# A change to a kernel

A Trainium2 kernel in Tile for eight cores. Each change is traced through the code before it is run; then its result is given, and at the end why.

## The inputs

From the reference program:

~~~python
kernel_name = 'mk_adj_preln_d2_adj_r2_8fb99b'
~~~

The reference program's inputs, by name, type and shape, before any split over the cores:

~~~text
x: bfloat16 [2048, 256]
adj: bfloat16 [2048, 2048]
L0_gnn_W_sa: bfloat16 [256, 256]
L0_gnn_a_sa: bfloat16 [1, 512]
L0_gnn_W_gcnb: bfloat16 [256, 256]
L0_gnn_b_gcnb: bfloat16 [256]
L0_gnn_Wa: bfloat16 [1, 512]
L0_gnn_ba: bfloat16 [1]
L0_gnn_Wb: bfloat16 [1, 512]
L0_gnn_bb: bfloat16 [1]
L1_gnn_weight: bfloat16 [256, 256]
L1_gnn_bias: bfloat16 [256]
L1_gnn_node_w: bfloat16 [256, 1]
L1_gnn_edge_w: bfloat16 [256, 256]
~~~

## The kernel

This version passes the check below.

~~~python
from concourse import mybir
from concourse.masks import make_identity
A = mybir.AluOpType
F = mybir.ActivationFunctionType
E = mybir.EngineType
f32 = mybir.dt.float32
bf = mybir.dt.bfloat16
X = mybir.AxisListType.X
NEG = -9000000000000000.0
def input_shard_spec():
    eight = ("core_a", "core_b", "hbm")
    return {"x": (eight, None), "adj": (eight, None)}
def kernel(tc, ins, outs):
    with tc.manual_schedule(engines={E.PE, E.DVE, E.Activation, E.Pool, E.SP}):
        emit(tc, ins, outs)
def emit(tc, ins, outs):
    nc = tc.nc
    out = outs[0]
    V, S, G, T = nc.vector, nc.scalar, nc.gpsimd, nc.tensor
    sp, ac = nc.sync, nc.scalar
    with tc.sbuf_pool(name="sb", bufs=1) as sb, tc.sbuf_pool(name="wk", bufs=2) as wk, tc.psum_pool(
        name="ps", bufs=1
    ) as ps:
        def bank(b, shape, dt, name):
            return ps.tile(list(shape), dt, name=name, offset=2048 * b)
        def late(dma, after):
            tc.add_manual_dep(
                dma.ins,
                after.ins.name,
                mybir.DependencyInfo(mybir.DependencyClass.Sync, mybir.DependencyReason.DATA),
                reason="keep the DMA engines free for the exchange",
            )
        sra = sb.tile([128, 8, 2], f32, name="sra")
        h0a = [sb.tile([128, 8, 256], bf, name=f"h0a{t}") for t in range(2)]
        hwa = sb.tile([128, 8, 516], bf, name="hwa")
        kTa = [sb.tile([128, 8, 256], bf, name=f"kTa{t}") for t in range(2)]
        supa = [sb.tile([128, 8, 129], f32, name=f"supa{t}") for t in range(2)]
        oa = [sb.tile([128, 8, 256], bf, name=f"oa{t}") for t in range(2)]
        xb = sb.tile([128, 2, 256], bf, name="xb")
        sp.dma_start(out=xb[:], in_=ins["x"][:, :].rearrange("(t p) d -> p t d", p=128))
        Wsa = sb.tile([128, 2, 256], bf, name="Wsa")
        sp.dma_start(out=Wsa[:], in_=ins["L0_gnn_W_sa"][:, :].rearrange("(k p) h -> p k h", p=128))
        rowA = sb.tile([4, 128], bf, name="rowA")
        sp.dma_start(out=rowA[:], in_=ins["L0_gnn_a_sa"][:, :].rearrange("o (r c) -> (o r) c", c=128))
        adj = sb.tile([128, 2, 2048], bf, name="adj")
        adjv = ins["adj"][:, :].rearrange("(t p) j -> p t j", p=128)
        for h in range(2):
            sp.dma_start(out=adj[:, :, h * 1024 : h * 1024 + 1024], in_=adjv[:, :, h * 1024 : h * 1024 + 1024])
        rowB = sb.tile([10, 128], bf, name="rowB")
        sp.dma_start(out=rowB[0:4, :], in_=ins["L0_gnn_Wa"][:, :].rearrange("o (r c) -> (o r) c", c=128))
        sp.dma_start(out=rowB[4:8, :], in_=ins["L0_gnn_Wb"][:, :].rearrange("o (r c) -> (o r) c", c=128))
        sp.dma_start(out=rowB[8:10, :], in_=ins["L1_gnn_node_w"][:, :].rearrange("(r c) o -> (r o) c", c=128))
        brow = sb.tile([1, 258], bf, name="brow")
        sp.dma_start(out=brow[:, 0:256], in_=ins["L0_gnn_b_gcnb"][:].unsqueeze(0))
        sp.dma_start(out=brow[:, 256:257], in_=ins["L0_gnn_ba"][:].unsqueeze(0))
        sp.dma_start(out=brow[:, 257:258], in_=ins["L0_gnn_bb"][:].unsqueeze(0))
        half = sb.tile([128, 2], f32, name="half")
        V.memset(half[:], -0.5)
        ones = sb.tile([128, 128], bf, name="ones")
        V.memset(ones[:], 1.0)
        onesf = sb.tile([128, 128], f32, name="onesf")
        V.memset(onesf[:], 1.0)
        tbl = sb.tile([128, 2], f32, name="tbl")
        S.activation(tbl[:], half[:], F.Exp)
        idn = sb.tile([128, 128], bf, name="idn")
        make_identity(nc, idn[:])
        cc_ctx = tc.collective(
            replica_groups=[list(range(8))],
            shared_outs=[t[:] for t in (sra, *h0a, hwa, *kTa, *supa, *oa)],
            sems=10,
        )
        with cc_ctx as cc:
            def bcast(i, dst, src):
                inc = cc.remote_dma_broadcast_einops(dst, src, remote_sem=cc.sems[i], repeat="R p f -> S p R f")
                cc.wait_inc(cc.sems[i], inc, acquire=[dst])
                return cc.last_trigger
            def spin(dst, n):
                for _ in range(n):
                    T.matmul(dst, lhsT=ones[:], rhs=ones[:, 0:1].to_broadcast([128, 512]), start=True, stop=True)
            warm = bank(0, [128, 512], f32, "warm")
            spin(warm[:], 6)
            st = sb.tile([128, 2, 6], f32, name="st")
            mv = sb.tile([128, 2, 2], f32, name="mv")
            ve = sb.tile([128, 2], f32, name="ve")
            r0 = sb.tile([128, 2], f32, name="r0")
            for t in range(2):
                V.bn_stats(st[:, t], xb[:, t])
            for t in range(2):
                V.bn_aggr(mv[:, t], st[:, t])
            V.tensor_scalar(ve[:], mv[:, :, 1], 1e-5, None, A.add)
            G.tensor_tensor(r0[:], ve[:], half[:], A.pow)
            hc = sb.tile([128, 2, 256], f32, name="hc")
            h0 = sb.tile([128, 2, 256], bf, name="h0")
            for t in range(2):
                V.tensor_scalar(hc[:, t], xb[:, t], mv[:, t, 0:1], 0.0, A.subtract, A.max)
            ctp = bank(2, [128, 4], bf, "ctp")
            T.transpose(ctp[:], rowA[:], idn[0:4, 0:4])
            colA = sb.tile([128, 4], bf, name="colA")
            S.copy(colA[:], ctp[:])
            wtp = bank(1, [128, 2, 256], bf, "wtp")
            for hk in range(2):
                for dk in range(2):
                    T.transpose(wtp[:, hk, dk * 128 : dk * 128 + 128], Wsa[:, dk, hk * 128 : hk * 128 + 128], idn[:])
            WsT = sb.tile([128, 2, 256], bf, name="WsT")
            S.copy(WsT[:], wtp[:])
            spin(warm[:], 1)
            wrp = bank(3, [128, 256], f32, "wrp")
            for hk in range(2):
                T.matmul(
                    wrp[:],
                    lhsT=colA[:, 2 + hk : 3 + hk].to_broadcast([128, 128]),
                    rhs=WsT[:, hk],
                    start=hk == 0,
                    stop=hk == 1,
                )
            wlp = bank(6, [128, 2], f32, "wlp")
            for dk in range(2):
                for hk in range(2):
                    T.matmul(
                        wlp[:, dk : dk + 1],
                        lhsT=WsT[:, hk, dk * 128 : dk * 128 + 128],
                        rhs=colA[:, hk : hk + 1],
                        start=hk == 0,
                        stop=hk == 1,
                    )
            adjT = sb.tile([128, 16, 256], bf, name="adjT")
            adp = []
            def adj_tr(q):
                adp.append(bank((4, 1, 6, 7)[q], [128, 4, 256], bf, f"adp{q}"))
                for jj in range(4):
                    J = 2 * (4 * (q // 2) + jj) + q % 2
                    for t in range(2):
                        T.transpose(adp[q][:, jj, t * 128 : t * 128 + 128], adj[:, t, J * 128 : J * 128 + 128], idn[:])
            S.activation(h0[:, 0], hc[:, 0], F.Copy, scale=r0[:, 0:1])
            V.tensor_scalar(h0[:, 1], hc[:, 1], r0[:, 1:2], None, A.mult)
            raw = sb.tile([128, 2], f32, name="raw")
            srm = sb.tile([128, 2], f32, name="srm")
            for t in range(2):
                junk = wk.tile([128, 256], f32, name="junk")
                V.tensor_tensor_reduce(junk[:], hc[:, t], wrp[:], 1.0, 0.0, A.mult, A.add, raw[:, t : t + 1])
            whi = sb.tile([128, 2], bf, name="whi")
            V.tensor_copy(whi[:], wlp[:])
            V.tensor_tensor(srm[:], raw[:], r0[:], A.mult)
            wlo = sb.tile([128, 2], bf, name="wlo")
            V.tensor_tensor(wlo[:], wlp[:], whi[:], A.subtract)
            bcast(0, sra[:], srm[:])
            for t in range(2):
                bcast(1 + t, h0a[t][:], h0[:, t])
            htp = bank(2, [128, 2, 256], bf, "htp")
            for t in (1, 0):
                for k in range(2):
                    T.transpose(htp[:, k, t * 128 : t * 128 + 128], h0[:, t, k * 128 : k * 128 + 128], idn[:])
            hT = sb.tile([128, 2, 256], bf, name="hT")
            S.copy(hT[:], htp[:])
            adj_tr(0)
            slp = bank(5, [128, 256], f32, "slp")
            n = 0
            for k in range(2):
                for w in (whi, wlo):
                    T.matmul(slp[:], lhsT=w[:, k : k + 1].to_broadcast([128, 128]), rhs=hT[:, k], start=n == 0, stop=n == 3)
                    n += 1
            bjo = sb.tile([128, 2], f32, name="bjo")
            S.activation(bjo[:], srm[:], F.Exp, scale=-0.01)
            slb = sb.tile([128, 256], f32, name="slb")
            S.copy(slb[:], slp[:])
            V.tensor_copy(adjT[:, 0:4], adp[0][:])
            adj_tr(1)
            hwp = bank(3, [128, 2, 256], f32, "hwp")
            for t in range(2):
                for k in range(2):
                    T.matmul(hwp[:, t], lhsT=hT[:, k, t * 128 : t * 128 + 128], rhs=Wsa[:, k], start=k == 0, stop=k == 1)
            slc = bank(0, [128, 2], f32, "slc")
            for t in range(2):
                n = 0
                for k in range(2):
                    for w in (whi, wlo):
                        T.matmul(
                            slc[:, t : t + 1],
                            lhsT=hT[:, k, t * 128 : t * 128 + 128],
                            rhs=w[:, k : k + 1],
                            start=n == 0,
                            stop=n == 3,
                        )
                        n += 1
            adj_tr(2)
            hw = sb.tile([128, 2, 258], bf, name="hw")
            for c in range(2):
                G.tensor_copy(hw[:, :, 256 + c], bjo[:])
            S.copy(adjT[:, 4:8], adp[1][:])
            for t in range(2):
                mark = S.activation(hw[:, t, 0:256], hwp[:, t], F.Copy, scale=bjo[:, t : t + 1])
            epb = sb.tile([128, 2], f32, name="epb")
            S.activation(epb[:], slc[:], F.Exp, scale=0.01)
            hwv = hwa[:].rearrange("p r (t f) -> p r t f", t=2)
            Wgx = sb.tile([128, 2, 258], bf, name="Wgx")
            late(sp.dma_start(out=Wgx[:, :, 0:256], in_=ins["L0_gnn_W_gcnb"][:, :].rearrange("(k p) h -> p k h", p=128)), mark)
            Ew = sb.tile([128, 2, 256], bf, name="Ew")
            sp.dma_start(out=Ew[:], in_=ins["L1_gnn_edge_w"][:, :].rearrange("(k p) h -> p k h", p=128))
            Wt = sb.tile([128, 2, 256], bf, name="Wt")
            sp.dma_start(out=Wt[:], in_=ins["L1_gnn_weight"][:, :].rearrange("(k p) h -> p k h", p=128))
            biasb = sb.tile([128, 256], bf, name="biasb")
            sp.dma_start(out=biasb[:], in_=ins["L1_gnn_bias"][:].partition_broadcast(128))
            ET = sb.tile([128, 16, 256], bf, name="ET")
            BIG = 1.0e9
            nms, zts = [], []
            def nm_g(g):
                nm = wk.tile([128, 4, 256], bf, name="nm")
                V.tensor_scalar(nm[:], adjT[:, g * 4 : g * 4 + 4], 0.0, BIG, A.is_equal, A.mult)
                nms.append(nm)
                zts.append(wk.tile([128, 4, 256], f32, name="zt", bufs=3))
            def sr_col(g, jj):
                return sra[:, 4 * (g // 2) + jj, g % 2 : g % 2 + 1]
            def z_g(g, lo, hi):
                for jj in range(lo, hi):
                    V.scalar_tensor_tensor(zts[g][:, jj], slb[:], sr_col(g, jj), nms[g][:, jj], A.add, A.max)
            zps = {}
            def z_pool_a(g, jj):
                zps[g] = wk.tile([128, 256], f32, name="zp")
                G.tensor_scalar(zps[g][:], slb[:], sr_col(g, jj), 0.0, A.add, A.max)
            def z_pool_b(g, jj):
                G.tensor_tensor(zts[g][:, jj], zps[g][:], nms[g][:, jj], A.add)
            def exp_g(g):
                S.activation(ET[:, g * 4 : g * 4 + 4], zts[g][:], F.Exp, scale=-0.99)
            agg = bank(0, [128, 512], f32, "agg")
            def t_mm(g):
                t = g % 2
                for rr in range(4):
                    r = 4 * (g // 2) + rr
                    for k in range(2):
                        T.matmul(
                            agg[:, k * 256 : k * 256 + 256],
                            lhsT=h0a[t][:, r, k * 128 : k * 128 + 128],
                            rhs=adjT[:, g * 4 + rr],
                            start=g == 0 and rr == 0 and k == 0,
                            stop=g == 3 and rr == 3 and k == 1,
                        )
            ctb = bank(2, [128, 10], bf, "ctb")
            nm_g(0)
            z_pool_a(1, 3)
            bcast(3, hwa[:], hw[:].rearrange("p t f -> p (t f)"))
            z_g(0, 0, 4)
            t_mm(0)
            adj_tr(3)
            nm_g(1)
            z_pool_b(1, 3)
            z_pool_a(2, 3)
            exp_g(0)
            z_g(1, 0, 3)
            t_mm(1)
            S.copy(adjT[:, 8:12], adp[2][:])
            V.tensor_copy(adjT[:, 12:16], adp[3][:])
            nm_g(2)
            z_pool_b(2, 3)
            z_pool_a(3, 3)
            exp_g(1)
            z_g(2, 0, 3)
            t_mm(2)
            nm_g(3)
            z_pool_b(3, 3)
            exp_g(2)
            z_g(3, 0, 3)
            t_mm(3)
            V.tensor_scalar(epb[:], epb[:], 1e-5, None, A.mult)
            T.transpose(ctb[:], rowB[:], idn[0:10, 0:10])
            TT = sb.tile([128, 2, 256], bf, name="TT")
            S.copy(TT[:], agg[:].rearrange("p (k i) -> p k i", k=2))
            exp_g(3)
            colB = sb.tile([128, 10], bf, name="colB")
            V.tensor_copy(colB[:], ctb[:])
            for k in range(2):
                V.tensor_copy(Wgx[:, k, 256:258], colB[:, k : 5 + k : 4])
            nmask = sb.tile([128, 2, 2048], bf, name="nmask")
            V.tensor_scalar(nmask[:, 0], adj[:, 0], 0.0, NEG, A.is_le, A.mult)
            xh = sb.tile([128, 2, 256], f32, name="xh")
            V.tensor_scalar(xh[:], xb[:], 0.5, None, A.add)
            xa = [bank((1, 4)[t], [128, 257], f32, f"xa{t}") for t in range(2)]
            def u_mm(ti, lo, hi):
                for Q in range(lo, hi):
                    q = Q // 4
                    r, tj = 4 * (q // 2) + Q % 4, q % 2
                    T.matmul(
                        xa[ti][:],
                        lhsT=ET[:, Q, ti * 128 : ti * 128 + 128],
                        rhs=hwv[:, r, tj, 0:257],
                        start=Q == 0,
                        stop=Q == 15,
                    )
            atts, xbss, cas = [], [], []
            def xb_mm(t):
                xbp = bank(2 + t, [128, 258], f32, f"xbp{t}")
                for k in range(2):
                    T.matmul(xbp[:], lhsT=TT[:, k, t * 128 : t * 128 + 128], rhs=Wgx[:, k], start=k == 0, stop=False)
                T.matmul(xbp[:], lhsT=ones[0:1, 0:128], rhs=brow[:], start=False, stop=False)
                for k in range(2):
                    T.matmul(
                        xbp[:, 256:258],
                        lhsT=hT[:, k, t * 128 : t * 128 + 128],
                        rhs=colB[:, 2 + k : 7 + k : 4],
                        start=False,
                        stop=k == 1,
                    )
                return xbp
            u_mm(0, 0, 12)
            xbps = [xb_mm(0), xb_mm(1)]
            u_mm(0, 12, 16)
            for t in range(2):
                att = sb.tile([128, 2], f32, name=f"att{t}")
                S.activation(att[:], xbps[t][:, 256:258], F.Tanh, scale=0.5)
                atts.append(att)
            for t in range(2):
                V.tensor_scalar(atts[t][:], atts[t][:], 0.5, 0.5, A.mult, A.add)
            for t in range(2):
                xbs = sb.tile([128, 256], f32, name=f"xbs{t}")
                V.tensor_scalar(xbs[:], xbps[t][:, 0:256], atts[t][:, 1:2], None, A.mult)
                xbss.append(xbs)
            u_mm(1, 0, 16)
            etp = bank(6, [128, 2, 256], bf, "etp")
            for hk in range(2):
                for dk in range(2):
                    T.transpose(etp[:, hk, dk * 128 : dk * 128 + 128], Ew[:, dk, hk * 128 : hk * 128 + 128], idn[:])
            EwT = sb.tile([128, 2, 256], bf, name="EwT")
            M = sb.tile([128, 2, 256], bf, name="M")
            mps = bank(7, [128, 512], f32, "mps")
            def m_mm():
                for dk in range(2):
                    for hk in range(2):
                        T.matmul(
                            mps[:, dk * 256 : dk * 256 + 256],
                            lhsT=EwT[:, hk, dk * 128 : dk * 128 + 128],
                            rhs=EwT[:, hk],
                            start=hk == 0,
                            stop=hk == 1,
                        )
            x1 = sb.tile([128, 2, 256], f32, name="x1")
            x1b = sb.tile([128, 2, 256], f32, name="x1b")
            h1 = sb.tile([128, 2, 256], bf, name="h1")
            h1T = sb.tile([128, 2, 2, 128], bf, name="h1T")
            gT = sb.tile([128, 2, 2, 128], bf, name="gT")
            sup = [sb.tile([128, 129], f32, name=f"sup{t}") for t in range(2)]
            y = sb.tile([128, 2, 256], f32, name="y")
            th = sb.tile([128, 2, 256], f32, name="th")
            st1 = sb.tile([128, 2, 6], f32, name="st1")
            mv1 = sb.tile([128, 2, 2], f32, name="mv1")
            ve1 = sb.tile([128, 2], f32, name="ve1")
            r1 = sb.tile([128, 2], f32, name="r1")
            c1 = sb.tile([128, 2, 256], f32, name="c1")
            ca = sb.tile([128, 2, 2], f32, name="ca")
            def tail_y(t):
                V.scalar_tensor_tensor(y[:, t], xa[t][:, 0:256], ca[:, t, 1:2], xbss[t][:], A.mult, A.add)
                S.activation(th[:, t], y[:, t], F.Tanh, scale=0.5)
            def tail_x(t):
                V.scalar_tensor_tensor(x1[:, t], th[:, t], 0.5, xh[:, t], A.mult, A.add)
                V.bn_stats(st1[:, t], x1[:, t])
                V.bn_aggr(mv1[:, t], st1[:, t])
                V.tensor_scalar(ve1[:, t : t + 1], mv1[:, t, 1:2], 1e-5, None, A.add)
                G.tensor_tensor(r1[:, t : t + 1], ve1[:, t : t + 1], half[:, 0:1], A.pow)
                V.tensor_scalar(c1[:, t], x1[:, t], mv1[:, t, 0:1], 0.0, A.subtract, A.max)
            def tail_h(t):
                V.tensor_scalar(h1[:, t], c1[:, t], r1[:, t : t + 1], None, A.mult)
                h1p = bank((0, 5)[t], [128, 2, 128], bf, f"h1p{t}")
                for k in range(2):
                    T.transpose(h1p[:, k], h1[:, t, k * 128 : k * 128 + 128], idn[:])
                return h1p
            def tail_t(t, h1p):
                V.tensor_copy(h1T[:, t], h1p[:])
                bcast(4 + t, kTa[t][:], h1T[:, t].rearrange("p k i -> p (k i)"))
            def tail_c(t):
                V.tensor_tensor(ca[:, t, 0:1], xa[t][:, 256:257], epb[:, t : t + 1], A.add)
                V.reciprocal(ca[:, t, 0:1], ca[:, t, 0:1])
                V.tensor_tensor(ca[:, t, 1:2], ca[:, t, 0:1], atts[t][:, 0:1], A.mult)
            def tail_g(t):
                gp = bank(2 + t, [128, 2, 128], f32, f"gp{t}")
                for dk in range(2):
                    for k in range(2):
                        T.matmul(gp[:, dk], lhsT=M[:, k, dk * 128 : dk * 128 + 128], rhs=h1T[:, t, k], start=k == 0, stop=k == 1)
                S.copy(gT[:, t], gp[:])
            def tail_s(t):
                sup_p = bank(6 + t, [128, 257], f32, f"supp{t}")
                for k in range(2):
                    T.matmul(sup_p[:, 0:256], lhsT=h1T[:, t, k], rhs=Wt[:, k], start=k == 0, stop=k == 1)
                for k in range(2):
                    T.matmul(sup_p[:, 256:257], lhsT=h1T[:, t, k], rhs=colB[:, 8 + k : 9 + k], start=k == 0, stop=k == 1)
                S.copy(sup[t][:, 0:128].bitcast(bf), sup_p[:, 0:256])
                S.copy(sup[t][:, 128:129], sup_p[:, 256:257])
            tail_c(0)
            tail_y(0)
            S.copy(EwT[:], etp[:])
            tail_x(0)
            m_mm()
            S.copy(M[:], mps[:].rearrange("p (k d) -> p k d", k=2))
            tail_c(1)
            hp0 = tail_h(0)
            tail_y(1)
            tail_t(0, hp0)
            tail_x(1)
            tail_g(0)
            tail_s(0)
            idle = bank(1, [128, 512], f32, "idle")
            spin(idle[:], 3)
            hp1 = tail_h(1)
            tail_t(1, hp1)
            tail_g(1)
            tail_s(1)
            V.tensor_scalar(nmask[:, 1], adj[:, 1], 0.0, NEG, A.is_le, A.mult)
            bcast(6, supa[0][:], sup[0][:])
            bcast(7, supa[1][:], sup[1][:])
            for t in range(2):
                G.tensor_tensor(x1b[:, t], x1[:, t], biasb[:], A.add)
            mx = sb.tile([128, 2, 2], f32, name="mx")
            nmx = sb.tile([128, 2, 2], f32, name="nmx")
            sm = sb.tile([128, 2, 2], f32, name="sm")
            na = sb.tile([128, 2], f32, name="na")
            eps, ems, Ps, pts, PTs = {}, {}, {}, {}, {}
            o_ps = [None, None]
            def l1_e(t, c):
                ep = bank((4, 0)[t], [128, 2, 512], f32, f"ep{t}{c}")
                for q in range(2):
                    for k in range(2):
                        T.matmul(
                            ep[:, q],
                            lhsT=gT[:, t, k],
                            rhs=kTa[c][:, q * 4 : q * 4 + 4, k * 128 : k * 128 + 128],
                            start=k == 0,
                            stop=k == 1,
                        )
                eps[t, c] = ep
            def l1_max(t, c):
                em = wk.tile([128, 1024], f32, name="em")
                mk = nmask[:, t].rearrange("p (r u i) -> p r u i", u=2, i=128)[:, :, c]
                V.tensor_tensor_reduce(
                    em[:].rearrange("p (r i) -> p r i", i=128),
                    eps[t, c][:].rearrange("p q (r i) -> p (q r) i", i=128),
                    mk,
                    1.0,
                    -3.0e38,
                    A.add,
                    A.max,
                    mx[:, t, c : c + 1],
                )
                V.tensor_scalar(nmx[:, t, c : c + 1], mx[:, t, c : c + 1], -1.0, None, A.mult)
                ems[t, c] = em
            def l1_exp(t, c):
                P = wk.tile([128, 1024], bf, name="P")
                S.activation(P[:], ems[t, c][:], F.Exp, bias=nmx[:, t, c : c + 1], accum_out=sm[:, t, c : c + 1])
                Ps[t, c] = P
            def l1_tr(t, c):
                pt = bank(2 + t, [128, 8, 128], bf, f"pt{t}{c}")
                for r in range(8):
                    T.transpose(pt[:, r], Ps[t, c][:, r * 128 : r * 128 + 128], idn[:])
                pts[t, c] = pt
            def l1_pt(t, c):
                PT = wk.tile([128, 8, 128], bf, name="PT")
                aT = adjT[:].rearrange("p (h u r) i -> p u h r i", h=2, u=2)[:, c, :, :, t * 128 : t * 128 + 128]
                V.tensor_tensor(
                    PT[:].rearrange("p (h r) i -> p h r i", h=2),
                    pts[t, c][:].rearrange("p (h r) i -> p h r i", h=2),
                    aT,
                    A.mult,
                )
                PTs[t, c] = PT
            def l1_av(t, c):
                if o_ps[t] is None:
                    o_ps[t] = bank(6 + t, [128, 2, 256], f32, f"ops{t}")
                sv = supa[c][:, :, 0:128].bitcast(bf)
                for r in range(8):
                    T.matmul(o_ps[t][:, c], lhsT=PTs[t, c][:, r], rhs=sv[:, r], start=r == 0, stop=r == 7)
            lg = sb.tile([128, 2, 8], f32, name="lg")
            lm = sb.tile([128, 1], f32, name="lm")
            gm = sb.tile([1, 1], f32, name="gm")
            ngm = sb.tile([128, 1], f32, name="ngm")
            le = sb.tile([128, 16], f32, name="le")
            ls = sb.tile([128, 1], f32, name="ls")
            oe = sb.tile([128, 2], f32, name="oe")
            lr = sb.tile([128, 1], f32, name="lr")
            idf = sb.tile([128, 128], f32, name="idf")
            G.tensor_copy(idf[:], idn[:])
            wsm = sb.tile([128, 2, 6], f32, name="wsm")
            def wsl(t):
                return (wsm[:, t, a:b] for a, b in ((0, 1), (1, 3), (3, 5), (5, 6)))
            def l1_w(t):
                m, w, ws, den = wsl(t)
                V.tensor_tensor(m, nmx[:, t, 0:1], nmx[:, t, 1:2], A.min)
                S.activation(w, mx[:, t], F.Exp, bias=m)
                V.tensor_tensor(ws, w, sm[:, t], A.mult)
                V.tensor_tensor(den, ws[:, 0:1], ws[:, 1:2], A.add)
                V.reciprocal(den, den)
            def l1_n(t):
                m, w, ws, den = wsl(t)
                V.tensor_scalar(w, w, den, na[:, t : t + 1], A.mult, A.mult)
            def l1_out(t):
                w = wsm[:, t, 1:3]
                acc = wk.tile([128, 256], f32, name="acc")
                V.scalar_tensor_tensor(acc[:], o_ps[t][:, 0], w[:, 0:1], x1b[:, t], A.mult, A.add)
                ob = wk.tile([128, 256], bf, name="ob")
                V.scalar_tensor_tensor(ob[:], o_ps[t][:, 1], w[:, 1:2], acc[:], A.mult, A.add)
                bcast(8 + t, oa[t][:], ob[:])
                ov = out[:, :].rearrange("(r u p) d -> p r u d", r=8, u=2)
                sp.dma_start(out=ov[:, :, t], in_=oa[t][:])
            l1_e(0, 0)
            l1_max(0, 0)
            l1_exp(0, 0)
            l1_e(1, 0)
            l1_max(1, 0)
            l1_exp(1, 0)
            l1_e(0, 1)
            l1_tr(0, 0)
            l1_max(0, 1)
            l1_exp(0, 1)
            l1_pt(0, 0)
            l1_e(1, 1)
            l1_tr(1, 0)
            l1_max(1, 1)
            l1_exp(1, 1)
            l1_pt(1, 0)
            l1_tr(0, 1)
            l1_av(0, 0)
            l1_pt(0, 1)
            for t in range(2):
                V.tensor_copy(lg[:, t], supa[t][:, :, 128])
            V.reduce_max(lm[:], lg[:].rearrange("p t r -> p (t r)"), X)
            lmp = bank(4, [1, 128], f32, "lmp")
            l1_tr(1, 1)
            T.transpose(lmp[:], lm[:], idf[:])
            l1_av(0, 1)
            V.tensor_reduce(gm[:], lmp[:], X, A.max, negate=True)
            l1_pt(1, 1)
            gmp = bank(0, [128, 1], f32, "gmp")
            T.matmul(gmp[:], lhsT=onesf[0:1, :], rhs=gm[:], start=True, stop=True)
            l1_av(1, 0)
            V.tensor_copy(ngm[:], gmp[:])
            S.activation(le[:], lg[:].rearrange("p t r -> p (t r)"), F.Exp, bias=ngm[:], accum_out=ls[:])
            for t in range(2):
                S.activation(oe[:, t : t + 1], sup[t][:, 128:129], F.Exp, bias=ngm[:])
            l1_w(0)
            l1_w(1)
            lsp = bank(4, [128, 1], f32, "lsp")
            T.matmul(lsp[:], lhsT=onesf[:], rhs=ls[:], start=True, stop=True)
            l1_av(1, 1)
            V.reciprocal(lr[:], lsp[:])
            V.tensor_scalar(na[:], oe[:], lr[:], None, A.mult)
            l1_n(0)
            l1_n(1)
            l1_out(0)
            l1_out(1)
~~~

## The check

Each version is built for the chip and then run in the instruction-level simulator with its race detector on. The run must end, and the outputs must be finite and agree with the reference within bounds. A version can fail by a data race, a semaphore race, a deadlock, NaN or inf, wrong values, a read of memory that it has not written, or a refusal by the build. The simulator fills memory that was never written with NaN and refuses most reads of bytes that still belong to an earlier tile. Tile gives a tile its slot at its first write; tiles of one tag take their slots in the order in which the code first writes them, while other ready work may be reordered; a deadlock over slots is found when the kernel is built. The race detector takes semaphore waits and drains, with what follows from them, as order. Queue order serves between TensorE's matmuls and transposes, except in the row-tile case below; on another engine it does not order a compute instruction's write after an earlier compute instruction's read, whatever the distance. It also counts as data races, when nothing orders them, two engines on one PSUM bank and 32-partition quadrant, reads included; two matmuls from different row tiles of one tiling mode into one bank and quadrant; and two Pool instructions in which different Q7 cores both read or both write the same 16 partitions, the cores being counted from each operand's start partition. A wait on an engine's compute instruction covers its earlier compute instructions. Most reads of SBUF or PSUM bytes last written under another tensor's name are refused, padding included.

## Change 1, to the kernel above

~~~diff
--- before.py
+++ after.py
@@ -78,7 +78,7 @@
                 for _ in range(n):
                     T.matmul(dst, lhsT=ones[:], rhs=ones[:, 0:1].to_broadcast([128, 512]), start=True, stop=True)
             warm = bank(0, [128, 512], f32, "warm")
-            spin(warm[:], 6)
+            spin(warm[:], 5)
             st = sb.tile([128, 2, 6], f32, name="st")
             mv = sb.tile([128, 2, 2], f32, name="mv")
             ve = sb.tile([128, 2], f32, name="ve")
@@ -93,16 +93,16 @@
             h0 = sb.tile([128, 2, 256], bf, name="h0")
             for t in range(2):
                 V.tensor_scalar(hc[:, t], xb[:, t], mv[:, t, 0:1], 0.0, A.subtract, A.max)
+            wtp = [bank(1 + 4 * hk, [128, 256], bf, f"wtp{hk}") for hk in range(2)]
+            WsT = sb.tile([128, 2, 256], bf, name="WsT")
+            for hk in range(2):
+                for dk in range(2):
+                    T.transpose(wtp[hk][:, dk * 128 : dk * 128 + 128], Wsa[:, dk, hk * 128 : hk * 128 + 128], idn[:])
+                S.copy(WsT[:, hk], wtp[hk][:])
             ctp = bank(2, [128, 4], bf, "ctp")
             T.transpose(ctp[:], rowA[:], idn[0:4, 0:4])
             colA = sb.tile([128, 4], bf, name="colA")
-            S.copy(colA[:], ctp[:])
-            wtp = bank(1, [128, 2, 256], bf, "wtp")
-            for hk in range(2):
-                for dk in range(2):
-                    T.transpose(wtp[:, hk, dk * 128 : dk * 128 + 128], Wsa[:, dk, hk * 128 : hk * 128 + 128], idn[:])
-            WsT = sb.tile([128, 2, 256], bf, name="WsT")
-            S.copy(WsT[:], wtp[:])
+            V.tensor_copy(colA[:], ctp[:])
             spin(warm[:], 1)
             wrp = bank(3, [128, 256], f32, "wrp")
             for hk in range(2):
@@ -135,14 +135,15 @@
             V.tensor_scalar(h0[:, 1], hc[:, 1], r0[:, 1:2], None, A.mult)
             raw = sb.tile([128, 2], f32, name="raw")
             srm = sb.tile([128, 2], f32, name="srm")
+            whi = sb.tile([128, 2], bf, name="whi")
+            wlo = sb.tile([128, 2], bf, name="wlo")
             for t in range(2):
                 junk = wk.tile([128, 256], f32, name="junk")
                 V.tensor_tensor_reduce(junk[:], hc[:, t], wrp[:], 1.0, 0.0, A.mult, A.add, raw[:, t : t + 1])
-            whi = sb.tile([128, 2], bf, name="whi")
-            V.tensor_copy(whi[:], wlp[:])
+                if t == 0:
+                    V.tensor_copy(whi[:], wlp[:])
+            V.tensor_tensor(wlo[:], wlp[:], whi[:], A.subtract)
             V.tensor_tensor(srm[:], raw[:], r0[:], A.mult)
-            wlo = sb.tile([128, 2], bf, name="wlo")
-            V.tensor_tensor(wlo[:], wlp[:], whi[:], A.subtract)
             bcast(0, sra[:], srm[:])
             for t in range(2):
                 bcast(1 + t, h0a[t][:], h0[:, t])
@@ -169,7 +170,7 @@
             for t in range(2):
                 for k in range(2):
                     T.matmul(hwp[:, t], lhsT=hT[:, k, t * 128 : t * 128 + 128], rhs=Wsa[:, k], start=k == 0, stop=k == 1)
-            slc = bank(0, [128, 2], f32, "slc")
+            slc = bank(2, [128, 2], f32, "slc")
             for t in range(2):
                 n = 0
                 for k in range(2):
@@ -183,6 +184,7 @@
                         )
                         n += 1
             adj_tr(2)
+            adj_tr(3)
             hw = sb.tile([128, 2, 258], bf, name="hw")
             for c in range(2):
                 G.tensor_copy(hw[:, :, 256 + c], bjo[:])
@@ -240,7 +242,6 @@
             bcast(3, hwa[:], hw[:].rearrange("p t f -> p (t f)"))
             z_g(0, 0, 4)
             t_mm(0)
-            adj_tr(3)
             nm_g(1)
             z_pool_b(1, 3)
             z_pool_a(2, 3)
@@ -270,7 +271,7 @@
             for k in range(2):
                 V.tensor_copy(Wgx[:, k, 256:258], colB[:, k : 5 + k : 4])
             nmask = sb.tile([128, 2, 2048], bf, name="nmask")
-            V.tensor_scalar(nmask[:, 0], adj[:, 0], 0.0, NEG, A.is_le, A.mult)
+            V.tensor_scalar(nmask[:, 0], adj[:, 0], 0.0, -NEG, A.is_le, A.mult)
             xh = sb.tile([128, 2, 256], f32, name="xh")
             V.tensor_scalar(xh[:], xb[:], 0.5, None, A.add)
             xa = [bank((1, 4)[t], [128, 257], f32, f"xa{t}") for t in range(2)]
@@ -303,21 +304,19 @@
             u_mm(0, 0, 12)
             xbps = [xb_mm(0), xb_mm(1)]
             u_mm(0, 12, 16)
-            for t in range(2):
+            def xbs_t(t):
                 att = sb.tile([128, 2], f32, name=f"att{t}")
                 S.activation(att[:], xbps[t][:, 256:258], F.Tanh, scale=0.5)
+                V.tensor_scalar(att[:], att[:], 0.5, 0.5, A.mult, A.add)
                 atts.append(att)
-            for t in range(2):
-                V.tensor_scalar(atts[t][:], atts[t][:], 0.5, 0.5, A.mult, A.add)
-            for t in range(2):
                 xbs = sb.tile([128, 256], f32, name=f"xbs{t}")
-                V.tensor_scalar(xbs[:], xbps[t][:, 0:256], atts[t][:, 1:2], None, A.mult)
+                V.tensor_scalar(xbs[:], xbps[t][:, 0:256], att[:, 1:2], None, A.mult)
                 xbss.append(xbs)
-            u_mm(1, 0, 16)
             etp = bank(6, [128, 2, 256], bf, "etp")
             for hk in range(2):
                 for dk in range(2):
                     T.transpose(etp[:, hk, dk * 128 : dk * 128 + 128], Ew[:, dk, hk * 128 : hk * 128 + 128], idn[:])
+            u_mm(1, 0, 16)
             EwT = sb.tile([128, 2, 256], bf, name="EwT")
             M = sb.tile([128, 2, 256], bf, name="M")
             mps = bank(7, [128, 512], f32, "mps")
@@ -350,10 +349,14 @@
                 S.activation(th[:, t], y[:, t], F.Tanh, scale=0.5)
             def tail_x(t):
                 V.scalar_tensor_tensor(x1[:, t], th[:, t], 0.5, xh[:, t], A.mult, A.add)
+            def tail_b(t):
                 V.bn_stats(st1[:, t], x1[:, t])
+            def tail_a(t):
                 V.bn_aggr(mv1[:, t], st1[:, t])
+            def tail_v(t):
                 V.tensor_scalar(ve1[:, t : t + 1], mv1[:, t, 1:2], 1e-5, None, A.add)
                 G.tensor_tensor(r1[:, t : t + 1], ve1[:, t : t + 1], half[:, 0:1], A.pow)
+            def tail_m(t):
                 V.tensor_scalar(c1[:, t], x1[:, t], mv1[:, t, 0:1], 0.0, A.subtract, A.max)
             def tail_h(t):
                 V.tensor_scalar(h1[:, t], c1[:, t], r1[:, t : t + 1], None, A.mult)
@@ -364,16 +367,19 @@
             def tail_t(t, h1p):
                 V.tensor_copy(h1T[:, t], h1p[:])
                 bcast(4 + t, kTa[t][:], h1T[:, t].rearrange("p k i -> p (k i)"))
-            def tail_c(t):
-                V.tensor_tensor(ca[:, t, 0:1], xa[t][:, 256:257], epb[:, t : t + 1], A.add)
-                V.reciprocal(ca[:, t, 0:1], ca[:, t, 0:1])
-                V.tensor_tensor(ca[:, t, 1:2], ca[:, t, 0:1], atts[t][:, 0:1], A.mult)
+            def tail_c(t, i):
+                if i == 0:
+                    V.tensor_tensor(ca[:, t, 0:1], xa[t][:, 256:257], epb[:, t : t + 1], A.add)
+                elif i == 1:
+                    V.reciprocal(ca[:, t, 0:1], ca[:, t, 0:1])
+                else:
+                    V.tensor_tensor(ca[:, t, 1:2], ca[:, t, 0:1], atts[t][:, 0:1], A.mult)
             def tail_g(t):
                 gp = bank(2 + t, [128, 2, 128], f32, f"gp{t}")
                 for dk in range(2):
                     for k in range(2):
                         T.matmul(gp[:, dk], lhsT=M[:, k, dk * 128 : dk * 128 + 128], rhs=h1T[:, t, k], start=k == 0, stop=k == 1)
-                S.copy(gT[:, t], gp[:])
+                S.activation(gT[:, t], gp[:], F.Copy, scale=-1.0)
             def tail_s(t):
                 sup_p = bank(6 + t, [128, 257], f32, f"supp{t}")
                 for k in range(2):
@@ -382,48 +388,52 @@
                     T.matmul(sup_p[:, 256:257], lhsT=h1T[:, t, k], rhs=colB[:, 8 + k : 9 + k], start=k == 0, stop=k == 1)
                 S.copy(sup[t][:, 0:128].bitcast(bf), sup_p[:, 0:256])
                 S.copy(sup[t][:, 128:129], sup_p[:, 256:257])
-            tail_c(0)
+            xbs_t(0)
+            for i in range(3):
+                tail_c(0, i)
             tail_y(0)
+            xbs_t(1)
             S.copy(EwT[:], etp[:])
             tail_x(0)
             m_mm()
+            tail_b(0)
+            tail_c(1, 0)
+            tail_a(0)
+            tail_c(1, 1)
+            tail_v(0)
+            tail_c(1, 2)
+            tail_m(0)
+            tail_y(1)
             S.copy(M[:], mps[:].rearrange("p (k d) -> p k d", k=2))
-            tail_c(1)
             hp0 = tail_h(0)
-            tail_y(1)
+            tail_x(1)
             tail_t(0, hp0)
-            tail_x(1)
+            tail_b(1)
+            tail_a(1)
+            tail_v(1)
+            tail_m(1)
             tail_g(0)
             tail_s(0)
             idle = bank(1, [128, 512], f32, "idle")
             spin(idle[:], 3)
-            hp1 = tail_h(1)
-            tail_t(1, hp1)
-            tail_g(1)
-            tail_s(1)
-            V.tensor_scalar(nmask[:, 1], adj[:, 1], 0.0, NEG, A.is_le, A.mult)
-            bcast(6, supa[0][:], sup[0][:])
-            bcast(7, supa[1][:], sup[1][:])
-            for t in range(2):
-                G.tensor_tensor(x1b[:, t], x1[:, t], biasb[:], A.add)
+            V.tensor_scalar(nmask[:, 1], adj[:, 1], 0.0, -NEG, A.is_le, A.mult)
             mx = sb.tile([128, 2, 2], f32, name="mx")
-            nmx = sb.tile([128, 2, 2], f32, name="nmx")
-            sm = sb.tile([128, 2, 2], f32, name="sm")
+            sm = sb.tile([128, 2, 3], f32, name="sm")
             na = sb.tile([128, 2], f32, name="na")
             eps, ems, Ps, pts, PTs = {}, {}, {}, {}, {}
             o_ps = [None, None]
-            def l1_e(t, c):
-                ep = bank((4, 0)[t], [128, 2, 512], f32, f"ep{t}{c}")
-                for q in range(2):
-                    for k in range(2):
-                        T.matmul(
-                            ep[:, q],
-                            lhsT=gT[:, t, k],
-                            rhs=kTa[c][:, q * 4 : q * 4 + 4, k * 128 : k * 128 + 128],
-                            start=k == 0,
-                            stop=k == 1,
-                        )
-                eps[t, c] = ep
+            def l1_e(t, c, part=range(4)):
+                if part[0] == 0:
+                    eps[t, c] = bank((4, 0)[t], [128, 2, 512], f32, f"ep{t}{c}")
+                for i in part:
+                    q, k = divmod(i, 2)
+                    T.matmul(
+                        eps[t, c][:, q],
+                        lhsT=gT[:, t, k],
+                        rhs=kTa[c][:, q * 4 : q * 4 + 4, k * 128 : k * 128 + 128],
+                        start=k == 0,
+                        stop=k == 1,
+                    )
             def l1_max(t, c):
                 em = wk.tile([128, 1024], f32, name="em")
                 mk = nmask[:, t].rearrange("p (r u i) -> p r u i", u=2, i=128)[:, :, c]
@@ -432,22 +442,31 @@
                     eps[t, c][:].rearrange("p q (r i) -> p (q r) i", i=128),
                     mk,
                     1.0,
-                    -3.0e38,
+                    3.0e38,
                     A.add,
-                    A.max,
+                    A.min,
                     mx[:, t, c : c + 1],
                 )
-                V.tensor_scalar(nmx[:, t, c : c + 1], mx[:, t, c : c + 1], -1.0, None, A.mult)
                 ems[t, c] = em
             def l1_exp(t, c):
                 P = wk.tile([128, 1024], bf, name="P")
-                S.activation(P[:], ems[t, c][:], F.Exp, bias=nmx[:, t, c : c + 1], accum_out=sm[:, t, c : c + 1])
                 Ps[t, c] = P
-            def l1_tr(t, c):
-                pt = bank(2 + t, [128, 8, 128], bf, f"pt{t}{c}")
-                for r in range(8):
-                    T.transpose(pt[:, r], Ps[t, c][:, r * 128 : r * 128 + 128], idn[:])
-                pts[t, c] = pt
+                pieces = 2 if (t, c) == (1, 1) else 1
+                w = 1024 // pieces
+                for i in range(pieces):
+                    S.activation(
+                        P[:, i * w : i * w + w],
+                        ems[t, c][:, i * w : i * w + w],
+                        F.Exp,
+                        scale=-1.0,
+                        bias=mx[:, t, c : c + 1],
+                        accum_out=sm[:, t, c + i : c + i + 1],
+                    )
+            def l1_tr(t, c, lo=0, hi=8):
+                if lo == 0:
+                    pts[t, c] = bank(2 + t, [128, 8, 128], bf, f"pt{t}{c}")
+                for r in range(lo, hi):
+                    T.transpose(pts[t, c][:, r], Ps[t, c][:, r * 128 : r * 128 + 128], idn[:])
             def l1_pt(t, c):
                 PT = wk.tile([128, 8, 128], bf, name="PT")
                 aT = adjT[:].rearrange("p (h u r) i -> p u h r i", h=2, u=2)[:, c, :, :, t * 128 : t * 128 + 128]
@@ -457,13 +476,22 @@
                     aT,
                     A.mult,
                 )
-                PTs[t, c] = PT
+                PTs[t, c] = [PT[:, r] for r in range(8)]
+            def l1_last(t, c):
+                PTs[t, c] = []
+                for h in range(2):
+                    pt = bank((2 + t, 4)[h], [128, 4, 128], bf, f"ptl{h}")
+                    for r in range(4):
+                        T.transpose(pt[:, r], Ps[t, c][:, h * 512 + r * 128 : h * 512 + r * 128 + 128], idn[:])
+                    PT = sb.tile([128, 4, 128], bf, name=f"PTl{h}")
+                    V.tensor_tensor(PT[:], pt[:], adjT[:, h * 8 + c * 4 : h * 8 + c * 4 + 4, t * 128 : t * 128 + 128], A.mult)
+                    PTs[t, c] += [PT[:, r] for r in range(4)]
             def l1_av(t, c):
                 if o_ps[t] is None:
                     o_ps[t] = bank(6 + t, [128, 2, 256], f32, f"ops{t}")
                 sv = supa[c][:, :, 0:128].bitcast(bf)
                 for r in range(8):
-                    T.matmul(o_ps[t][:, c], lhsT=PTs[t, c][:, r], rhs=sv[:, r], start=r == 0, stop=r == 7)
+                    T.matmul(o_ps[t][:, c], lhsT=PTs[t, c][r], rhs=sv[:, r], start=r == 0, stop=r == 7)
             lg = sb.tile([128, 2, 8], f32, name="lg")
             lm = sb.tile([128, 1], f32, name="lm")
             gm = sb.tile([1, 1], f32, name="gm")
@@ -479,66 +507,82 @@
                 return (wsm[:, t, a:b] for a, b in ((0, 1), (1, 3), (3, 5), (5, 6)))
             def l1_w(t):
                 m, w, ws, den = wsl(t)
-                V.tensor_tensor(m, nmx[:, t, 0:1], nmx[:, t, 1:2], A.min)
-                S.activation(w, mx[:, t], F.Exp, bias=m)
-                V.tensor_tensor(ws, w, sm[:, t], A.mult)
+                V.tensor_tensor(m, mx[:, t, 0:1], mx[:, t, 1:2], A.min)
+                S.activation(w, mx[:, t], F.Exp, scale=-1.0, bias=m)
+                if t == 1:
+                    V.tensor_tensor(sm[:, t, 1:2], sm[:, t, 1:2], sm[:, t, 2:3], A.add)
+                V.tensor_tensor(ws, w, sm[:, t, 0:2], A.mult)
                 V.tensor_tensor(den, ws[:, 0:1], ws[:, 1:2], A.add)
                 V.reciprocal(den, den)
             def l1_n(t):
                 m, w, ws, den = wsl(t)
                 V.tensor_scalar(w, w, den, na[:, t : t + 1], A.mult, A.mult)
+            accs = {}
+            def l1_acc(t):
+                w = wsm[:, t, 1:3]
+                accs[t] = wk.tile([128, 256], f32, name="acc")
+                V.scalar_tensor_tensor(accs[t][:], o_ps[t][:, 0], w[:, 0:1], x1b[:, t], A.mult, A.add)
             def l1_out(t):
                 w = wsm[:, t, 1:3]
-                acc = wk.tile([128, 256], f32, name="acc")
-                V.scalar_tensor_tensor(acc[:], o_ps[t][:, 0], w[:, 0:1], x1b[:, t], A.mult, A.add)
                 ob = wk.tile([128, 256], bf, name="ob")
-                V.scalar_tensor_tensor(ob[:], o_ps[t][:, 1], w[:, 1:2], acc[:], A.mult, A.add)
+                V.scalar_tensor_tensor(ob[:], o_ps[t][:, 1], w[:, 1:2], accs[t][:], A.mult, A.add)
+                ov = out[:, :].rearrange("(r u p) d -> p r u d", r=8, u=2)
                 bcast(8 + t, oa[t][:], ob[:])
-                ov = out[:, :].rearrange("(r u p) d -> p r u d", r=8, u=2)
                 sp.dma_start(out=ov[:, :, t], in_=oa[t][:])
-            l1_e(0, 0)
+            l1_e(0, 0, [0])
+            hp1 = tail_h(1)
+            tail_t(1, hp1)
+            l1_e(0, 0, [1, 2])
+            tail_g(1)
+            l1_e(0, 0, [3])
+            tail_s(1)
+            bcast(6, supa[0][:], sup[0][:])
+            bcast(7, supa[1][:], sup[1][:])
+            for t in range(2):
+                G.tensor_tensor(x1b[:, t], x1[:, t], biasb[:], A.add)
             l1_max(0, 0)
             l1_exp(0, 0)
             l1_e(1, 0)
             l1_max(1, 0)
             l1_exp(1, 0)
+            l1_tr(0, 0)
+            l1_pt(0, 0)
             l1_e(0, 1)
-            l1_tr(0, 0)
             l1_max(0, 1)
             l1_exp(0, 1)
-            l1_pt(0, 0)
             l1_e(1, 1)
             l1_tr(1, 0)
             l1_max(1, 1)
             l1_exp(1, 1)
             l1_pt(1, 0)
-            l1_tr(0, 1)
-            l1_av(0, 0)
-            l1_pt(0, 1)
             for t in range(2):
                 V.tensor_copy(lg[:, t], supa[t][:, :, 128])
             V.reduce_max(lm[:], lg[:].rearrange("p t r -> p (t r)"), X)
+            l1_av(0, 0)
             lmp = bank(4, [1, 128], f32, "lmp")
-            l1_tr(1, 1)
             T.transpose(lmp[:], lm[:], idf[:])
-            l1_av(0, 1)
             V.tensor_reduce(gm[:], lmp[:], X, A.max, negate=True)
-            l1_pt(1, 1)
+            l1_tr(0, 1)
+            l1_pt(0, 1)
             gmp = bank(0, [128, 1], f32, "gmp")
             T.matmul(gmp[:], lhsT=onesf[0:1, :], rhs=gm[:], start=True, stop=True)
-            l1_av(1, 0)
             V.tensor_copy(ngm[:], gmp[:])
             S.activation(le[:], lg[:].rearrange("p t r -> p (t r)"), F.Exp, bias=ngm[:], accum_out=ls[:])
             for t in range(2):
                 S.activation(oe[:, t : t + 1], sup[t][:, 128:129], F.Exp, bias=ngm[:])
             l1_w(0)
-            l1_w(1)
-            lsp = bank(4, [128, 1], f32, "lsp")
+            l1_last(1, 1)
+            l1_av(0, 1)
+            lsp = bank(0, [128, 1], f32, "lsp")
             T.matmul(lsp[:], lhsT=onesf[:], rhs=ls[:], start=True, stop=True)
-            l1_av(1, 1)
             V.reciprocal(lr[:], lsp[:])
             V.tensor_scalar(na[:], oe[:], lr[:], None, A.mult)
             l1_n(0)
+            l1_acc(0)
+            l1_out(0)
+            l1_av(1, 0)
+            l1_w(1)
             l1_n(1)
-            l1_out(0)
+            l1_acc(1)
+            l1_av(1, 1)
             l1_out(1)
~~~

### Trace

1. Hunks in order.
- `spin(warm[:], 5)`: one fewer filler matmul, bank 0.
- `wtp` becomes two tiles in banks 1 and 5, each copied to its half of `WsT`; `ctp` (bank 2) comes later and VectorE writes `colA`.
- `whi` is copied between the two reduces; `wlo` precedes `srm`.
- `slc` moves from bank 0 to bank 2; `adj_tr(3)` (bank 7) moves ahead of the `hw` copies.
- `nmask` sign flips to `-NEG`, `gT` is scaled by -1, the reduce uses min, and `nmx` goes away.
- `att`/`xbs` become `xbs_t`; `etp` precedes `u_mm(1, 0, 16)`.
- `tail_x` and `tail_c` are split and interleaved across t.
- `sm` is widened to 3; `l1_exp(1, 1)` runs in two pieces.
- `l1_e` takes `part`; parts of `l1_e(0, 0)` surround `tail_h(1)`, `tail_t(1)`, `tail_g(1)`, `tail_s(1)`.
- `l1_last` uses banks 3 and 4 and SBUF tiles `PTl0`, `PTl1`; `lsp` goes to bank 0; `l1_acc` is split from `l1_out`.

2. Front banks. `wtp0` holds bank 1 until `S.copy(WsT[:, 0], ...)`; `adp1` in bank 1 is first written by `adj_tr(1)`, much later. `wtp1` holds bank 5 until its copy; `slp` follows the matmuls that need `WsT`. `ctp` in bank 2 is read by `V.tensor_copy(colA[:], ctp[:])` before `htp` is written. These lifetimes are disjoint in code order.

3. Does `slc` in bank 2 meet `htp`? The last read of `htp` is `S.copy(hT[:], htp[:])`, and the `slc` matmuls read `hT`. The next owner, `ctb`, is first written after `t_mm(3)`, while `epb` read `slc` before that. Bank 7 for `adp3` has no earlier owner, and `mps` comes after `V.tensor_copy(adjT[:, 12:16], adp[3][:])`. Both close.

4. Signs. With `gT` negated, ep = -e and em = -e + 9e15 where masked. The min with start 3.0e38 gives mx = -max(e). `scale=-1.0, bias=mx` gives exp(e - max). In `l1_w`, m = min of the two mx = -(overall max), and w = exp(-mx + m) = exp(max_c - max). This matches the old arithmetic. For (1,1) the pieces have w = 512 and write `sm[:, 1, 1:2]` and `sm[:, 1, 2:3]`; `l1_w(1)` adds them. Column 2 for t = 0 is never written, but `sm[:, t, 0:2]` does not read it.

5. `l1_last` indices. h=0, c=1 reads `adjT` 4..7; h=1 reads 12..15. The old view (h u r) with u = c gives the same blocks. P columns h*512 + r*128 are rank 4h+r, which agrees with `sv[:, r]`. Bank 3 was `pt10`, read by `l1_pt(1, 0)` earlier; bank 4 was `lmp`, read by the `gm` reduce earlier.

6. Rotating tags with two slots. `P` goes 00, 10, 01, 11: P01 needs P00 released, and `l1_tr(0, 0)` stands before `l1_exp(0, 1)`. P11 needs P10, and `l1_tr(1, 0)` stands before `l1_exp(1, 1)`. `PT` goes 00, 10, 01: the third needs `l1_av(0, 0)`, written before `l1_pt(0, 1)`. `em` is freed by each exp in turn. No cycle here.

7. Tail interleave. `xbs_t(0)` appends `atts[0]` before `tail_c(0, 2)` reads it, and `xbs_t(1)` precedes `tail_c(1, 2)`. `ca[:, 1]` is finished before `tail_y(1)`. `tail_h(0)` follows `tail_v(0)`, which writes `r1`, and `tail_m(0)`, which writes `c1`. `etp` in bank 6 comes after the `adp2` copy. `idle` in bank 1 follows `tail_y(0)`, the last read of `xa0`. All reads have their writers.

8. The split `l1_e(0, 0)`. `if part[0] == 0: eps[t, c] = bank((4, 0)[t], [128, 2, 512], f32, ...)`. Two times 512 fp32 is 4096 bytes, so `ep00` covers offsets 8192 to 12287, banks 4 and 5. The call `l1_e(0, 0, [0])` does i = 0, q = 0, k = 0, writing bank 4 with start. That is the tile's first write, so it takes its whole place, bank 5 included.

9. Next in code is `hp1 = tail_h(1)`: `h1p = bank((0, 5)[t], [128, 2, 128], bf, ...)`, so `h1p1` is at offset 10240, bank 5, inside `ep00`. Could `ep00` be dead by then? No: `l1_e(0, 0, [1, 2])` writes it with i = 1 (bank 4) and i = 2 (bank 5), `[3]` writes bank 5 again, and `l1_max(0, 0)` reads both banks. All of those stand after the first write of `h1p1`.

10. Who waits on whom? The first transpose into `h1p1` needs bank 5, so it waits for `ep00`'s release, which depends on all its accessors, `l1_max(0, 0)` last. That reduce needs i = 1, 2, 3. Those matmuls are TensorE instructions behind the transposes, and the kernel runs under `tc.manual_schedule(engines={E.PE, ...})`, which keeps PE in the written order. The Trainium skill's TensorE page lets only LDWEIGHTS move ahead, with matmuls starting and completing in program order. So the transposes wait for matmuls queued behind them: a cycle.

11. Does a second edge close the same loop? `l1_max(0, 0)` on VectorE stands behind `V.tensor_copy(h1T[:, 1], h1p[:])` in `tail_t(1)`, which reads the very transposes that wait. So VectorE's written order blocks the release too, even if PE could slide.

12. Would byte order alone be sound if no tile owned the place? i = 0 and 1 touch only bank 4; bank 5 is written by the transposes, copied out, then written by i = 2 with start. No value would be lost. The hazard is therefore ownership of the tile, not a wrong sum. In the earlier order `h1p1` was copied out before `ep00` was first written, so this overlap is new.

13. Remaining places. `ep10` in banks 0 and 1 follows `h1p0` and `idle`; `ep01` follows `l1_max(0, 0)`; `gmp` then `lsp` in bank 0 come after `l1_max(1, 1)`, and `ngm` reads `gmp` before `lsp`. `l1_av(1, 1)` writes the bank that `l1_acc(1)` reads earlier in code, on one tile, so it is ordered. Broadcasts 4 to 9 keep their order and semaphore indices.

14. Weighing. One fault stands: `h1p1` asks for bank 5 while `ep00` owns banks 4 and 5, and `ep00` can be released only by work queued behind `h1p1`. It holds on any schedule that keeps the written order. The forecast is a slot deadlock found at the build. The doubt is whether tiles with explicit offsets wait for the whole earlier tile or only for its bytes.

Verdict before the run: it deadlocks (chance of passing: 17 in 100).

### Result

The version deadlocked.

~~~text
concourse.bass_interp.DeadlockException: Deadlock detected!
Tile h1p1_531 (needed by I-532, InstMatmult from kernel.py::365) is waiting for a slot of tag 'offset=10240 bytes=2048 bufs=1 align_bytes=32' of pool 'ps' (bufs=1); live tiles on the bytes of that tag's free slots: ep00_528.
If tiles on the same bytes must be live at the same time, give one of them other bytes, for example with offset= or a larger ring window.
Core 0, ins I-533, InstMatmult from kernel.py::365 deadlocked waiting for instruction I-532, InstMatmult from kernel.py::365 to start in instruction I-533
Core 0, ins I-534, InstTensorCopy from kernel.py::368 deadlocked waiting for instruction I-532, InstMatmult from kernel.py::365 to complete in instruction I-534
Core 0, ins I-534, InstTensorCopy from kernel.py::368 deadlocked waiting for instruction I-533, InstMatmult from kernel.py::365 to complete in instruction I-534
Core 0, ins I-535, InstRemoteDMABroadcastHostgenTriggerAnt from kernel.py::74 deadlocked waiting for instruction I-534, InstTensorCopy from kernel.py::368 to complete in instruction I-535
Core 0, ins I-536, InstRemoteWaitInc from kernel.py::75 deadlocked waiting for instruction I-535, InstRemoteDMABroadcastHostgenTriggerAnt from kernel.py::74 to complete in instruction I-536
Core 0, ins I-537, InstMatmult from kernel.py::430 deadlocked waiting for instruction I-533, InstMatmult from kernel.py::365 to start in instruction I-537
Core 0, ins I-538, InstMatmult from kernel.py::430 deadlocked waiting for instruction I-537, InstMatmult from kernel.py::430 to start in instruction I-538
Core 0, ins I-540, InstMatmult from kernel.py::381 deadlocked waiting for instruction I-534, InstTensorCopy from kernel.py::368 to complete in instruction I-540
Core 0, ins I-540, InstMatmult from kernel.py::381 deadlocked waiting for instruction I-538, InstMatmult from kernel.py::430 to start in instruction I-540
Core 0, ins I-541, InstMatmult from kernel.py::381 deadlocked waiting
~~~

## Trying a fix

Steps 9 and 10 found this: `h1p1_531` wants offset 10240, bank 5, while `ep00_528` is live there. The repair can give `h1p1` bytes outside banks 4 and 5. Bank 0 serves, free between `tail_t(0)` and `l1_e(1, 0)`, and keeps the split.

~~~diff
--- before.py
+++ after.py
@@ -361,5 +361,5 @@
             def tail_h(t):
                 V.tensor_scalar(h1[:, t], c1[:, t], r1[:, t : t + 1], None, A.mult)
-                h1p = bank((0, 5)[t], [128, 2, 128], bf, f"h1p{t}")
+                h1p = bank(0, [128, 2, 128], bf, f"h1p{t}")
                 for k in range(2):
                     T.transpose(h1p[:, k], h1[:, t, k * 128 : k * 128 + 128], idn[:])
~~~

`h1p1` now waits only for `h1p0`, whose last read is the copy in `tail_t(0)`, written earlier. `ep10` takes banks 0 and 1 only after `tail_t(1)` has copied `h1p1`, so no tile waits on later work. The PSUM total does not grow. The remaining risk is a fault behind the deadlock, in the min reduce, the split sums or `l1_last`; their places and slots recount cleanly, so a pass is likely. Chance of passing: 86 in 100.

The patched version passed the check.

The pass confirms that bank 0 is free for `h1p1` and that no second fault stood behind the deadlock; the patched version was not run on a chip. The patch cures the fault for the check. It keeps the split and adds no order: the new transposes read `h1[:, 1]`, which VectorE writes after the copy of `h1p0`. Bank 1, after the `idle` matmuls and before `ep10`, is another place that the code shows.

## Why change 1 failed

The deciding rule, shown by the message's "live tiles on the bytes", is that a tile holds all its bytes from its first write to its last access, whichever of its banks has been written. Before the change bank 5 was safe for `h1p1`, because `tail_h(1)` and `tail_t(1)` stood before the first call of `l1_e(0, 0)`.

On a chip. The build stops while the instructions are being ordered, so no program exists and nothing reaches a chip.

The trace in hindsight. The forecast was right, by the real cause: steps 8 to 10 decided it, and step 11 found the VectorE loop as well. Step 1 has one false item: parts of `l1_e(0, 0)` "surround" `tail_s(1)`. The last part, `[3]`, stands before `tail_s(1)`; nothing turns on it.

The message, which names `ep00_528` live on the bytes that `h1p1_531` wants, settles the doubt in step 14. Step 10's written order on TensorE is borne out by I-537 waiting for I-533 to start. The patched version, with nothing but the bank of `h1p1` changed, passed, which agrees with step 14's single fault.

To carry over. When a change splits the writes of a multi-bank PSUM tile around other work, list every tile first written between its first write and its last access that lies on any of its banks, including banks not yet written. Such a tile waits for the earlier one's release, so check that no access left to the earlier tile depends on that wait or stands behind it in an engine's queue.
